# A change to a kernel

A Trainium2 kernel in raw Bass. Each change is traced through the code before it is run; then its result is given, and at the end why.

## The inputs

From the reference program:

~~~python
kernel_name = 'mk_adj_resnorm_d1_adj_128_1341cc'
_drawn_inputs = setup_inputs
def setup_inputs(seed: int = 0):
    np.random.seed(seed)
    _w = jnp.asarray
    def _rec_inputs():
        import jax
        import jax.numpy as jnp
        _gk = jax.random.key(seed)
        x = -0.000929 + 1 * jax.random.normal(jax.random.fold_in(_gk, 1), (8192, 128), jnp.float32)
        _a = jax.random.bernoulli(jax.random.fold_in(_gk, 2), 0.00390625, (8192, 8192))
        _a = jnp.logical_or(_a, jnp.swapaxes(_a, -1, -2))
        _a = jnp.logical_or(_a, jnp.eye(8192, dtype=bool))
        adj = _a.astype(jnp.int32)
        return x, adj
    x, adj = _rec_inputs()
    def _L0_gnn_setup():
        import jax, jax.numpy as jnp
        import numpy as np
        N = 8192
        IN = 128
        OUT = 128
        THR = 0.0001
        ALPHA = 0.2
        NEG = -1000000000.0
        key = jax.random.key(seed)
        k1, k2, k3, k4 = jax.random.split(key, 4)
        inp = jax.random.normal(k1, (N, IN), jnp.float32)
        W = jax.random.normal(k2, (IN, OUT), jnp.float32) * (1.414 * np.sqrt(2.0 / (IN + OUT)))
        a = jax.random.normal(k3, (2 * OUT, 1), jnp.float32) * (1.414 * np.sqrt(2.0 / (2 * OUT + 1)))
        adj = jax.random.randint(k4, (N, N), 0, 2, jnp.int32)
        return {'input': inp, 'W': W, 'a': a, 'adj': adj, 'M': N}
    _L0_gnn_all = _L0_gnn_setup()
    _L0_gnn_in = {k: v for k, v in _L0_gnn_all.items() if k in ('W', 'a', )}
    del _L0_gnn_all
    return {
        "x": x,
        "adj": adj,
        "L0_gnn_W": _L0_gnn_in["W"],
        "L0_gnn_a": _L0_gnn_in["a"],
    }
def setup_inputs(seed=0):
    import zlib
    import numpy as np
    out = dict(_drawn_inputs(seed))
    spreads = {}
    factors = {}
    for name, (base, spread) in spreads.items():
        noise = np.random.default_rng([zlib.crc32(name.encode()), seed]).standard_normal(out[name].shape)
        drawn = base * np.exp(spread * noise) if base else spread * noise
        out[name] = jnp.asarray(drawn.astype(out[name].dtype))
    for name, factor in factors.items():
        out[name] = (out[name] * factor).astype(out[name].dtype)
    return out
~~~

## The kernel

This version passes the check below. Lines that stand in the diff are not repeated here, as marked.

~~~python
# ... lines 1 to 7 stand in the diff
    AX = mybir.AxisListType
    N, F = x.shape
    P = 128
    NT = N // P
    CH = 2048
    NCH = N // CH
    GB = 8
    GC = GB * P
    NG = N // GC
    GPC = CH // GC
    NTR = 2
    AHEAD = 3
    NPT = 4
# ... lines 21 to 30 stand in the diff
    with ctx:
        def sb(name, shape, dt=fp32):
            return ctx.enter_context(nc.sbuf_tensor(name, shape, dt))
# ... lines 34 to 46 stand in the diff
        adj_sb = sb("adj_sb", [P, NCH, CH], i32)
# ... lines 48 to 65 stand in the diff
        e_neg = sb("e_neg", [P, 2, F])
        x_res = sb("x_res", [P, 2, F])
# ... lines 68 to 83 stand in the diff
        consts_ready = sem("consts_ready")
        weights_loaded = sem("weights_loaded")
        WT_done = sem("WT_done")
# ... lines 87 to 112 stand in the diff
        thr_done = sem("thr_done")
        tr_done = sem("tr_done")
        evac_done = sem("evac_done")
        mm_done = sem("mm_done")
        g_ready = sem("g_ready")
        neg_ready = sem("neg_ready")
        eneg_ready = sem("eneg_ready")
        xres_loaded = [sem(f"xres_loaded{i}") for i in range(2)]
        y_link = sem("y_link")
# ... lines 122 to 130 stand in the diff
            for semaphore, value in waits:
                eng.wait_ge(semaphore, value)
            eng.sem_inc(passed, 1)
        def slots(eng, slot, last_lag, ahead=0, head=4):
            def straight(k):
                slot(k, k % 2, lambda lag: 0 <= k - lag < NT)
            for k in range(head):
                straight(k)
            with eng.Fori(head // 2, NT // 2 - ahead) as i:
                for u in range(2):
                    slot(i * 2 + u, u, lambda lag: True)
            for k in range(NT - 2 * ahead, NT + last_lag):
                straight(k)
        @block.sync
        def _(sp):
# ... lines 146 to 201 stand in the diff
                if live(3):
                    j = k - 3
                    nc.gpsimd.tensor_scalar(elu[:, :], g_sb[:, v, :], 0.0, -1.0, ALU.max, ALU.add)\
                      .then_inc(y_link, 1)
                    pool.wait_ge(y_link, j * 2 + 1)
                    pool.wait_ge(eneg_ready, k - 2)
                    nc.gpsimd.tensor_tensor(elu[:, :], elu[:, :], e_neg[:, v, :], ALU.add)\
                      .then_inc(y_link, 1)
                    pool.wait_ge(y_link, j * 2 + 2)
                    if isinstance(k, int):
                        pool.wait_ge(xres_loaded[v], 16 * (j // 2 + 1))
                    else:
                        pool.wait_ge(xres_loaded[v], (j + (1 if u == 0 else 2)) * 8)
                    nc.gpsimd.tensor_tensor(y_sb[:, v, :], elu[:, :], x_res[:, v, :], ALU.add)\
# ... lines 216 to 265 stand in the diff
                for u in range(2):
                    first(i * 2 + u, u, False)
            def relu(k, u, c):
# ... lines 269 to 277 stand in the diff
                nc.scalar.activation(pc, pc, ACT.Exp, bias=shift[:, u:u + 1],
                                     accum_out=sum_c[:, u, c:c + 1]).then_inc(exp_done, 1)
            def evac(k, g):
                n = k * NG + g
                act.wait_ge(tr_done, n + 1)
# ... lines 283 to 288 stand in the diff
                    act.wait_ge(rowmax_ready, k + 1)
                    nc.scalar.mul(shift[:, u:u + 1], row_max[:, u:u + 1], -1.0).then_inc(shift_ready, 1)
                    act.wait_ge(shift_ready, k + 1)
                    exp(k, u, 0)
                for c in range(NCH):
                    if live(0) and c + 1 < NCH:
                        exp(k, u, c + 1)
                    if live(1):
                        for g in range(c * GPC, (c + 1) * GPC):
# ... lines 298 to 351 stand in the diff
                    for c in range(NCH):
# ... lines 353 to 358 stand in the diff
                            accum_out=n_inv[:, u, c:c + 1]).then_inc(adj_used, 1)
                        wait_apart(dve, (adj_used, n + 1), (relu_done, n + 1))
                        nc.vector.tensor_tensor_reduce(
                            out=p_sb[:, u, cols], in0=p_sb[:, u, cols], in1=w_sb[:, c % 2, :],
                            scale=BIG, scalar=-4.0 * BIG, op0=ALU.subtract, op1=ALU.max,
                            accum_out=max_c[:, u, c:c + 1]).then_inc(masked_ready, 1)
# ... lines 365 to 372 stand in the diff
                        nc.vector.scalar_tensor_tensor(out=pc, in0=pc, scalar=stats[:, v, 1:2], in1=pc,
                                                       op0=ALU.is_ge, op1=ALU.mult).then_inc(thr_done, 1)
                        if c == 0:
# ... lines 376 to 386 stand in the diff
                    if not isinstance(k, int) or k >= 4:
                        dve.wait_ge(y_link, (k - 3) * 2)
                    nc.vector.scalar_tensor_tensor(
# ... lines 390 to 434 stand in the diff
                    if g % GPC == 0:
                        pe.wait_ge(thr_done, k * NCH + (g // GPC + 1))
                    if not peeled or n >= NTR:
                        pe.wait_ge(evac_done, n + (1 - NTR))
                    for b in range(GB):
                        at = g * GC + b * P
                        last = nc.tensor.transpose(tr_ps[g % NTR][:, b * P:(b + 1) * P],
                                                   p_sb[:, u, at:at + P], ident[:, :])
                    last.then_inc(tr_done, 1)
                def products(g):
                    pe.wait_ge(evac_done, k * NG + (g + 1))
                    if g == 0 and (not peeled or k >= 2):
                        pe.wait_ge(g_ready, k - 1)
                    for b in range(GB):
                        j = g * GB + b
                        last = nc.tensor.matmul(acc_ps[u][:, 0:F], pT[:, g % NPT, b * P:(b + 1) * P],
                                                h_sb[:, j, :], start=(j == 0), stop=(j == NT - 1))
                    last.then_inc(mm_done, 1)
                for g in range(NG + AHEAD):
                    if g < NG:
                        transposes(g)
                    if g >= AHEAD:
                        products(g - AHEAD)
            for k in range(2):
                tile(k, k, True)
            with pe.Fori(1, NT // 2) as i:
                for u in range(2):
                    tile(i * 2 + u, u, False)
_INS = ["x", "adj", "L0_gnn_W", "L0_gnn_a"]
def kernel(**inputs):
    import numpy as _np
    import concourse.bacc as _bacc
    from concourse import mybir as _mybir
    from concourse.bass_utils import run_bass_kernel_spmd as _run
    nc = _bacc.Bacc("TRN2", target_bir_lowering=False, num_devices=1)
    arrays, args = {}, []
    for name in _INS:
        array = _np.ascontiguousarray(inputs[name])
        arrays[f"in_{name}"] = array
# ... lines 474 to 480 stand in the diff
~~~

## The check

Each version is built for the chip and then run in the instruction-level simulator with its race detector on. The run must end, and the outputs must be finite and agree with the reference within bounds. A version can fail by a data race, a semaphore race, a deadlock, NaN or inf, wrong values, a read of memory that it has not written, or a refusal by the build. The simulator fills memory that was never written with NaN and refuses most reads of bytes that still belong to an earlier tile. The race detector takes semaphore waits and drains, with what follows from them, as order. Queue order serves between TensorE's matmuls and transposes, except in the row-tile case below; on another engine it does not order a compute instruction's write after an earlier compute instruction's read, whatever the distance. It also counts as data races, when nothing orders them, two engines on one PSUM bank and 32-partition quadrant, reads included; two matmuls from different row tiles of one tiling mode into one bank and quadrant; and two Pool instructions in which different Q7 cores both read or both write the same 16 partitions, the cores being counted from each operand's start partition. A wait on an engine's compute instruction covers its earlier compute instructions. Most reads of SBUF or PSUM bytes last written under another tensor's name are refused, padding included.

## Change 1, to the kernel above

~~~diff
--- before.py
+++ after.py
@@ -1,7 +1,7 @@
 import concourse.bass as bass
 from concourse import mybir
 from contextlib import ExitStack
-def graph_attention_layer(nc, x, adj, W, a, out):
+def graph_attention_layer(nc, x, adj, W, a, q_dram, out):
     fp32, u8, i32 = mybir.dt.float32, mybir.dt.uint8, mybir.dt.int32
     ALU = mybir.AluOpType
     ACT = mybir.ActivationFunctionType
@@ -21,10 +21,12 @@
     XB = 4
     XC = XB * P
     NX = NT // XB
+    NL = 4
     ALPHA, THR, EPS = 0.2, 1e-4, 1e-5
     BIG = float(2 ** 60)
     x_tiles = x.rearrange("(t p) f -> t p f", p=P)
-    x_steps = x.rearrange("(s t p) f -> s p t f", t=XB, p=P)
+    x_loads = x.rearrange("(s t p) f -> s p t f", t=NT // NL, p=P)
+    q_flat = q_dram.rearrange("t p -> (t p)")
     adj_tiles = adj.rearrange("(t p) n -> t p n", p=P)
     out_tiles = out.rearrange("(t p) f -> t p f", p=P)
     ctx = ExitStack()
@@ -34,13 +36,11 @@
         def sem(name):
             return ctx.enter_context(nc.semaphore(name))
         ident = sb("ident", [P, P])
-        ones = sb("ones", [P, P])
+        ones = sb("ones", [1, P])
         W_sb = sb("W_sb", [P, F])
         WT_sb = sb("WT_sb", [P, P])
         a3 = sb("a3", [P, 3])
         Wa = sb("Wa", [P, 3])
-        Wdst = sb("Wdst", [P, P])
-        Wsum = sb("Wsum", [P, P])
         h_sb = sb("h_sb", [P, NT, F])
         s_col = sb("s_col", [P, NT, 3])
         q_row = sb("q_row", [P, N])
@@ -48,18 +48,20 @@
         w_sb = sb("w_sb", [P, 2, CH])
         p_sb = sb("p_sb", [P, 2, N])
         pT = sb("pT", [P, NPT, GC])
-        x_in = pT[:, 0, :].rearrange("p (s t f) -> p s t f", s=2, t=XB)
-        xT = pT[:, 1, :].rearrange("p (s c) -> p s c", s=2)
+        xT = pT[:, 0, :].rearrange("p (s c) -> p s c", s=2)
+        x_all = p_sb[:, 1, :].rearrange("p (t f) -> p t f", f=F)
         n_inv = sb("n_inv", [P, 2, NCH])
-        q_min = sb("q_min", [P, NX])
+        d_max = sb("d_max", [P, 2])
         K_sb = sb("K_sb", [P, 2])
+        q_col = sb("q_col", [P, NT])
+        qT_sb = sb("qT_sb", [NT, P])
         r_bias = sb("r_bias", [P, NT])
         max_c = sb("max_c", [P, 2, NCH])
         row_max = sb("row_max", [P, 2])
         shift = sb("shift", [P, 2])
-        dead_row = p_sb[:, 1, :]
         sum_c = sb("sum_c", [P, 2, NCH])
-        stats = sb("stats", [P, 2, 4])
+        stats = sb("stats", [P, 2, 3])
+        addends = sb("addends", [P, 2, 3, NCH])
         gate = sb("gate", [P, 2, 3])
         g_sb = sb("g_sb", [P, 2, F])
         neg = sb("neg", [P, 2, F])
@@ -68,16 +70,16 @@
         y_sb = sb("y_sb", [P, 2, F])
         elu = sb("elu", [P, F])
         moments = sb("moments", [P, 2, 6])
-        eps = sb("eps", [P, 1])
-        ln = sb("ln", [P, 2, 6])
-        rs = sb("rs", [P, 2, 3])
+        consts = sb("consts", [P, 4])
+        ln = sb("ln", [P, 2, 2])
+        rs = sb("rs", [P, 2, 7])
         o_sb = sb("o_sb", [P, 2, F])
         tr_ps = [ctx.enter_context(nc.psum_tensor(f"tr_ps{i}", [P, GC], fp32)) for i in range(NTR)]
         acc_ps = [ctx.enter_context(nc.psum_tensor(f"acc_ps{i}", [P, 512], fp32)) for i in range(2)]
-        h_ps = ctx.enter_context(nc.psum_tensor("h_ps", [P, 512], fp32))
-        s_ps = ctx.enter_context(nc.psum_tensor("s_ps", [P, 512], fp32))
-        xT_ps, d_ps = tr_ps[0][:, 0:512], tr_ps[0][:, 512:1024]
-        sum_ps = tr_ps[1][:, 0:512]
+        h_ps = [ctx.enter_context(nc.psum_tensor(f"h_ps{i}", [P, 512], fp32)) for i in range(2)]
+        xT_ps = [tr_ps[i][:, 0:512] for i in range(2)]
+        s_ps = [tr_ps[i][:, 512:512 + 3 * XB] for i in range(2)]
+        k_ps = acc_ps[1]
         w_ps = acc_ps[0]
         passed = sem("passed")
         consts_zeroed = sem("consts_zeroed")
@@ -87,26 +89,30 @@
         WT_copied = sem("WT_copied")
         Wa_done = sem("Wa_done")
         Wa_copied = sem("Wa_copied")
-        W_ready = sem("W_ready")
-        xin_loaded = [sem(f"xin_loaded{i}") for i in range(2)]
+        x_loaded = [sem(f"x_loaded{i}") for i in range(NL)]
         xT_done = sem("xT_done")
         xT_copied = sem("xT_copied")
         first_mm = sem("first_mm")
-        rows_copied = sem("rows_copied")
         h_copied = sem("h_copied")
         adj_loaded = [sem(f"adj_loaded{c}") for c in range(NCH)]
         adj_used = sem("adj_used")
         inv_ready = sem("inv_ready")
         masked_ready = sem("masked_ready")
         rowmax_ready = sem("rowmax_ready")
-        qmin_done = sem("qmin_done")
+        dmax_done = sem("dmax_done")
+        dmaxT_done = sem("dmaxT_done")
+        dtop_done = sem("dtop_done")
+        dtop_spread = sem("dtop_spread")
         K_ready = sem("K_ready")
-        q_ready = sem("q_ready")
+        q_link = sem("q_link")
+        qT_done = sem("qT_done")
+        qT_copied = sem("qT_copied")
+        q_stored = sem("q_stored")
+        q_loaded = [sem(f"q_loaded{c}") for c in range(NCH)]
         bias_ready = sem("bias_ready")
         shift_ready = sem("shift_ready")
         relu_done = sem("relu_done")
         exp_done = sem("exp_done")
-        stats_link = sem("stats_link")
         stats_ready = sem("stats_ready")
         gate_link = sem("gate_link")
         gate_ready = sem("gate_ready")
@@ -122,9 +128,9 @@
         y_ready = sem("y_ready")
         moments_ready = sem("moments_ready")
         var_ready = sem("var_ready")
-        log_ready = sem("log_ready")
+        root_link = sem("root_link")
         rs_ready = sem("rs_ready")
-        out_link = sem("out_link")
+        out_ready = sem("out_ready")
         out_stored = [sem(f"out_stored{i}") for i in range(2)]
         block = ctx.enter_context(nc.Block())
         def wait_apart(eng, *waits):
@@ -146,56 +152,54 @@
             sp.dma_start(W_sb[:, :], W).then_inc(weights_loaded, 16)
             sp.dma_start(a3[:, 0:1], a[0:F, :]).then_inc(weights_loaded, 16)
             sp.dma_start(a3[:, 1:2], a[F:2 * F, :]).then_inc(weights_loaded, 16)
-            for s in range(2):
-                sp.dma_start(x_in[:, s, :, :], x_steps[s]).then_inc(xin_loaded[s], 16)
+            for i in range(NL):
+                sp.dma_start(x_all[:, i * (NT // NL):(i + 1) * (NT // NL), :], x_loads[i])\
+                  .then_inc(x_loaded[i], 16)
             for c in range(NCH):
                 sp.dma_start(adj_sb[:, c, :], adj_tiles[0, :, c * CH:(c + 1) * CH])\
                   .then_inc(adj_loaded[c], 16)
-            with sp.Fori(1, NX // 2) as i:
-                for u in range(2):
-                    sp.wait_ge(xT_done, i * 2 + (u - 1))
-                    sp.dma_start(x_in[:, u, :, :], x_steps[bass.ds(i * 2 + u, 1)].rearrange("s p t f -> p (s t) f"))\
-                      .then_inc(xin_loaded[u], 16)
-            with sp.Fori(1, NT) as k:
+            sp.wait_ge(qT_copied, 1)
+            sp.dma_start(q_dram, qT_sb[:, :]).then_inc(q_stored, 16)
+            sp.wait_ge(q_stored, 16)
+            for c in range(NCH):
+                sp.dma_start(q_row[:, c * CH:(c + 1) * CH],
+                             q_flat[c * CH:(c + 1) * CH].partition_broadcast(P))\
+                  .then_inc(q_loaded[c], 16)
+            def slot(k, u, live):
+                v = 1 - u
                 for c in range(NCH):
-                    sp.wait_ge(adj_used, k * NCH + (c + 1 - NCH))
-                    sp.dma_start(adj_sb[:, c, :],
-                                 adj_tiles[bass.ds(k, 1), :, c * CH:(c + 1) * CH]
-                                 .rearrange("t p n -> (t p) n"))\
-                      .then_inc(adj_loaded[c], 16)
+                    if live(0) and not (isinstance(k, int) and k == 0):
+                        sp.wait_ge(adj_used, k * NCH + (c + 1 - NCH))
+                        sp.dma_start(adj_sb[:, c, :],
+                                     adj_tiles[bass.ds(k, 1), :, c * CH:(c + 1) * CH]
+                                     .rearrange("t p n -> (t p) n"))\
+                          .then_inc(adj_loaded[c], 16)
+                    if c == 0 and live(3):
+                        if not isinstance(k, int) or k >= 5:
+                            sp.wait_ge(y_ready, k - 4)
+                        sp.dma_start(x_res[:, v, :], x_tiles[bass.ds(k - 3, 1)]
+                                     .rearrange("t p f -> (t p) f")).then_inc(xres_loaded[v], 16)
+                    if c == 1 and live(6):
+                        sp.wait_ge(out_ready, k - 5)
+                        sp.dma_start(out_tiles[bass.ds(k - 6, 1)].rearrange("t p f -> (t p) f"),
+                                     o_sb[:, u, :]).then_inc(out_stored[u], 16)
+            slots(sp, slot, 6, head=6)
+            for u in range(2):
+                sp.wait_ge(out_stored[u], 16 * (NT // 2))
         @block.gpsimd
         def _(pool):
             nc.gpsimd.memset(ident[:, :], 0.0).then_inc(consts_zeroed, 1)
             nc.gpsimd.memset(ones[:, :], 1.0).then_inc(consts_ready, 1)
             nc.gpsimd.memset(a3[:, 2:3], 1.0).then_inc(consts_ready, 1)
-            nc.gpsimd.memset(eps[:, :], EPS).then_inc(consts_ready, 1)
+            for i, value in enumerate((EPS, -EPS / 2, 1.5, float(CH))):
+                nc.gpsimd.memset(consts[:, i:i + 1], value).then_inc(consts_ready, 1)
             pool.wait_ge(consts_zeroed, 1)
             nc.gpsimd.affine_select(out=ident[:, :], in_=ident[:, :], compare_op=ALU.not_equal,
                                     fill=1.0, base=0, pattern=[[-1, P]], channel_multiplier=1)\
               .then_inc(consts_ready, 1)
             def slot(k, u, live):
                 v = 1 - u
-                if live(0):
-                    pool.wait_ge(exp_done, (k + 1) * NCH)
-                    nc.gpsimd.tensor_tensor(sum_c[:, u, 0:2], sum_c[:, u, 0:2], sum_c[:, u, 2:4],
-                                            ALU.add).then_inc(stats_link, 1)
-                    nc.gpsimd.tensor_tensor(n_inv[:, u, 0:2], n_inv[:, u, 0:2], n_inv[:, u, 2:4],
-                                            ALU.add).then_inc(stats_link, 1)
-                    pool.wait_ge(stats_link, k * 4 + 2)
-                    nc.gpsimd.tensor_tensor(stats[:, u, 0:1], sum_c[:, u, 0:1], sum_c[:, u, 1:2],
-                                            ALU.add).then_inc(stats_link, 1)
-                    nc.gpsimd.tensor_tensor(stats[:, u, 2:3], n_inv[:, u, 0:1], n_inv[:, u, 1:2],
-                                            ALU.add).then_inc(stats_link, 1)
-                    wait_apart(pool, (stats_link, k * 4 + 4))
-                    nc.gpsimd.tensor_scalar(stats[:, u, 3:4], stats[:, u, 2:3], -1.0, float(N),
-                                            ALU.mult, ALU.add).then_inc(stats_ready, 1)
-                    nc.gpsimd.tensor_scalar(stats[:, u, 1:2], stats[:, u, 0:1], THR, 0.0,
-                                            ALU.mult, ALU.add).then_inc(stats_ready, 1)
                 if live(2):
-                    if not isinstance(k, int) or k >= 4:
-                        pool.wait_ge(y_ready, k - 3)
-                    pool.dma_start(x_res[:, u, :], x_tiles[bass.ds(k - 2, 1)]
-                                   .rearrange("t p f -> (t p) f")).then_inc(xres_loaded[u], 16)
                     wait_apart(pool, (g_ready, k - 1))
                     nc.gpsimd.tensor_scalar(neg[:, u, :], g_sb[:, u, :], 0.0, 0.0, ALU.min, ALU.add)\
                       .then_inc(neg_ready, 1)
@@ -216,50 +220,28 @@
                       .then_inc(y_ready, 1)
                 if live(4):
                     j = k - 4
-                    pool.wait_ge(rs_ready, k - 3)
-                    nc.gpsimd.tensor_tensor(ln[:, u, 2:3], rs[:, u, 1:2], rs[:, u, 1:2], ALU.mult)\
-                      .then_inc(out_link, 1)
-                    pool.wait_ge(out_link, j * 5 + 1)
-                    nc.gpsimd.tensor_tensor(ln[:, u, 3:4], ln[:, u, 2:3], rs[:, u, 2:3], ALU.mult)\
-                      .then_inc(out_link, 1)
-                    wait_apart(pool, (out_link, j * 5 + 2))
-                    nc.gpsimd.tensor_scalar(ln[:, u, 4:5], ln[:, u, 3:4], -0.5, 1.5,
-                                            ALU.mult, ALU.add).then_inc(out_link, 1)
-                    pool.wait_ge(out_link, j * 5 + 3)
-                    nc.gpsimd.tensor_tensor(ln[:, u, 5:6], ln[:, u, 4:5], rs[:, u, 1:2], ALU.mult)\
-                      .then_inc(out_link, 1)
                     if not isinstance(k, int):
-                        wait_apart(pool, (out_link, j * 5 + 4), (out_stored[u], (j - u) * 8))
+                        wait_apart(pool, (rs_ready, k - 3), (out_stored[u], (j - u) * 8))
                     else:
-                        pool.wait_ge(out_link, j * 5 + 4)
+                        pool.wait_ge(rs_ready, k - 3)
                         if j >= 2:
                             pool.wait_ge(out_stored[u], 16 * (j // 2))
-                    nc.gpsimd.tensor_scalar(o_sb[:, u, :], y_sb[:, u, :], ln[:, u, 0:1], ln[:, u, 5:6],
-                                            ALU.subtract, ALU.mult).then_inc(out_link, 1)
-                    pool.wait_ge(out_link, j * 5 + 5)
-                    pool.dma_start(out_tiles[bass.ds(j, 1)].rearrange("t p f -> (t p) f"),
-                                   o_sb[:, u, :]).then_inc(out_stored[u], 16)
+                    nc.gpsimd.tensor_scalar(o_sb[:, u, :], y_sb[:, u, :], ln[:, u, 0:1], rs[:, u, 6:7],
+                                            ALU.subtract, ALU.mult).then_inc(out_ready, 1)
             slots(pool, slot, 4, head=6)
-            for u in range(2):
-                pool.wait_ge(out_stored[u], 16 * (NT // 2))
         @block.scalar
         def _(act):
             nc.scalar.preload_act_table_set("natural_log_exp_and_others")
-            act.wait_ge(consts_ready, 4)
+            act.wait_ge(consts_ready, 7)
             act.wait_ge(WT_done, 1)
             nc.scalar.copy(WT_sb[:, :], w_ps[:, 0:P]).then_inc(WT_copied, 1)
             act.wait_ge(Wa_done, 1)
             nc.scalar.copy(Wa[:, :], w_ps[:, 128:131]).then_inc(Wa_copied, 1)
-            act.wait_ge(Wa_copied, 1)
-            nc.scalar.mul(Wdst[:, :], ones[:, :], Wa[:, 1:2]).then_inc(W_ready, 1)
-            nc.scalar.mul(Wsum[:, :], ones[:, :], Wa[:, 2:3]).then_inc(W_ready, 1)
             def first(s, u, peeled):
                 act.wait_ge(xT_done, s + 1)
                 if not peeled:
                     act.wait_ge(first_mm, s - 1)
-                nc.scalar.copy(xT[:, u, :], xT_ps).then_inc(xT_copied, 1)
-                act.wait_ge(first_mm, s + 1)
-                nc.scalar.mul(q_row[:, bass.ds(s * XC, XC)], d_ps, -ALPHA / BIG).then_inc(rows_copied, 1)
+                nc.scalar.copy(xT[:, u, :], xT_ps[u]).then_inc(xT_copied, 1)
             for s in range(2):
                 first(s, s, True)
             with act.Fori(1, NX // 2) as i:
@@ -269,9 +251,9 @@
                 nc.scalar.activation(p_sb[:, u, c * CH:(c + 1) * CH], q_row[:, c * CH:(c + 1) * CH],
                                      ACT.Relu, bias=r_bias[:, bass.ds(k, 1)],
                                      scale=-(1 - ALPHA) / ALPHA).then_inc(relu_done, 1)
-            act.wait_ge(q_ready, NCH)
             act.wait_ge(bias_ready, 1)
             for c in range(NCH):
+                act.wait_ge(q_loaded[c], 16)
                 relu(0, 0, c)
             def exp(k, u, c):
                 pc = p_sb[:, u, c * CH:(c + 1) * CH]
@@ -283,6 +265,11 @@
                 if not isinstance(n, int) or n >= NPT:
                     act.wait_ge(mm_done, n + (1 - NPT))
                 nc.scalar.copy(pT[:, g % NPT, :], tr_ps[g % NTR][:, :]).then_inc(evac_done, 1)
+            def root(u, to, values, function=ACT.Identity, **kw):
+                nc.scalar.activation(rs[:, u, to:to + 1], values, function, **kw).then_inc(root_link, 1)
+            def stat(u, to, values, **kw):
+                nc.scalar.activation(addends[:, u, to, :], values, ACT.Identity,
+                                     accum_out=stats[:, u, to:to + 1], **kw).then_inc(stats_ready, 1)
             def slot(k, u, live):
                 v = 1 - u
                 if live(0):
@@ -298,54 +285,70 @@
                             evac(k - 1, g)
                     if live(-1):
                         relu(k + 1, v, c)
+                    if c == 1 and live(4):
+                        act.wait_ge(var_ready, k - 3)
+                        root(u, 0, ln[:, u, 1:2], bias=consts[:, 0:1])
+                        root(u, 1, ln[:, u, 1:2], scale=-0.5, bias=consts[:, 1:2])
+                    if c == 2 and live(4):
+                        act.wait_ge(root_link, (k - 4) * 6 + 1)
+                        root(u, 2, rs[:, u, 0:1], ACT.Ln)
+                    if c == 3 and live(4):
+                        act.wait_ge(root_link, (k - 4) * 6 + 3)
+                        root(u, 3, rs[:, u, 2:3], ACT.Exp, scale=-0.5)
                 if live(3):
                     act.wait_ge(neg_ready, k - 2)
                     nc.scalar.activation(e_neg[:, v, :], neg[:, v, :], ACT.Exp).then_inc(eneg_ready, 1)
                 if live(4):
-                    act.wait_ge(var_ready, k - 3)
-                    nc.scalar.activation(rs[:, u, 2:3], ln[:, u, 1:2], ACT.Identity, bias=eps[:, :])\
-                      .then_inc(log_ready, 1)
-                    act.wait_ge(log_ready, (k - 4) * 2 + 1)
-                    nc.scalar.activation(rs[:, u, 0:1], rs[:, u, 2:3], ACT.Ln).then_inc(log_ready, 1)
-                    act.wait_ge(log_ready, (k - 3) * 2)
-                    nc.scalar.activation(rs[:, u, 1:2], rs[:, u, 0:1], ACT.Exp, scale=-0.5)\
-                      .then_inc(rs_ready, 1)
+                    act.wait_ge(root_link, (k - 4) * 6 + 4)
+                    root(u, 4, rs[:, u, 3:4], scale=rs[:, u, 3:4])
+                if live(0):
+                    act.wait_ge(exp_done, (k + 1) * NCH)
+                    stat(u, 0, sum_c[:, u, :])
+                    stat(u, 1, sum_c[:, u, :], scale=THR)
+                if live(4):
+                    act.wait_ge(root_link, (k - 4) * 6 + 5)
+                    root(u, 5, rs[:, u, 4:5], scale=rs[:, u, 1:2], bias=consts[:, 2:3])
+                if live(0):
+                    stat(u, 2, n_inv[:, u, :], scale=-1.0, bias=consts[:, 3:4])
+                if live(4):
+                    act.wait_ge(root_link, (k - 3) * 6)
+                    nc.scalar.activation(rs[:, u, 6:7], rs[:, u, 5:6], ACT.Identity,
+                                         scale=rs[:, u, 3:4]).then_inc(rs_ready, 1)
             slots(act, slot, 4, ahead=1)
         @block.vector
         def _(dve):
-            def first(s):
+            def first(s, u):
                 dve.wait_ge(first_mm, s + 1)
                 nc.vector.tensor_copy(h_sb[:, bass.ds(s * XB, XB), :],
-                                      h_ps[:, :].rearrange("p (t f) -> p t f", t=XB)).then_inc(h_copied, 1)
+                                      h_ps[u][:, :].rearrange("p (t f) -> p t f", t=XB)).then_inc(h_copied, 1)
                 nc.vector.tensor_copy(s_col[:, bass.ds(s * XB, XB), :],
-                                      s_ps[:, 0:3 * XB].rearrange("p (t f) -> p t f", t=XB))\
-                  .then_inc(h_copied, 1)
-                nc.vector.tensor_scalar(dead_row[:, bass.ds(s * XC, XC)], sum_ps, 0.0, None,
-                                        ALU.is_equal).then_inc(h_copied, 1)
-                dve.wait_ge(rows_copied, s + 1)
-                nc.vector.tensor_reduce(q_min[:, bass.ds(s, 1)], q_row[:, bass.ds(s * XC, XC)], AX.X,
-                                        ALU.min).then_inc(qmin_done, 1)
-            with dve.Fori(0, NX) as s:
-                first(s)
-            dve.wait_ge(qmin_done, NX)
-            nc.vector.tensor_reduce(K_sb[:, 1:2], q_min[:, :], AX.X, ALU.min).then_inc(K_ready, 1)
-            dve.wait_ge(K_ready, 1)
-            nc.vector.tensor_scalar(K_sb[:, 0:1], K_sb[:, 1:2], -1.0, None, ALU.mult).then_inc(K_ready, 1)
+                                      s_ps[u].rearrange("p (t f) -> p t f", t=XB)).then_inc(h_copied, 1)
+            with dve.Fori(0, NX // 2) as i:
+                for u in range(2):
+                    first(i * 2 + u, u)
+            dve.wait_ge(h_copied, NX * 2)
+            nc.vector.tensor_reduce(d_max[:, 0:1], s_col[:, :, 1:2].rearrange("p t a -> p (t a)"),
+                                    AX.X, ALU.max).then_inc(dmax_done, 1)
+            dve.wait_ge(dmaxT_done, 1)
+            nc.vector.tensor_reduce(d_max[0:1, 1:2], k_ps[0:1, 0:P], AX.X, ALU.max).then_inc(dtop_done, 1)
+            dve.wait_ge(dtop_spread, 1)
+            nc.vector.tensor_scalar(K_sb[:, 0:1], k_ps[:, P:P + 1], ALPHA / BIG, None, ALU.mult)\
+              .then_inc(K_ready, 1)
+            nc.vector.tensor_scalar(K_sb[:, 1:2], k_ps[:, P:P + 1], (1 - ALPHA) / BIG, None, ALU.mult)\
+              .then_inc(K_ready, 1)
             dve.wait_ge(K_ready, 2)
-            nc.vector.tensor_scalar(K_sb[:, 1:2], K_sb[:, 0:1], (1 - ALPHA) / ALPHA, None,
-                                    ALU.mult).then_inc(K_ready, 1)
-            dve.wait_ge(h_copied, NX * 3)
-            for c in range(NCH):
-                cols = slice(c * CH, (c + 1) * CH)
-                nc.vector.scalar_tensor_tensor(out=q_row[:, cols], in0=q_row[:, cols],
-                                               scalar=K_sb[:, 0:1], in1=dead_row[:, cols],
-                                               op0=ALU.add, op1=ALU.max).then_inc(q_ready, 1)
-            dve.wait_ge(K_ready, 3)
+            nc.vector.tensor_scalar(q_col[:, :], s_col[:, :, 1:2].rearrange("p t a -> p (t a)"),
+                                    -ALPHA / BIG, K_sb[:, 0:1], ALU.mult, ALU.add).then_inc(q_link, 1)
+            dve.wait_ge(q_link, 1)
+            nc.vector.scalar_tensor_tensor(out=q_col[:, :],
+                                           in0=s_col[:, :, 2:3].rearrange("p t a -> p (t a)"),
+                                           scalar=0.0, in1=q_col[:, :],
+                                           op0=ALU.is_equal, op1=ALU.max).then_inc(q_link, 1)
             nc.vector.tensor_scalar(r_bias[:, :], s_col[:, :, 0:1].rearrange("p t a -> p (t a)"),
                                     (1 - ALPHA) / BIG, K_sb[:, 1:2], ALU.mult, ALU.add)\
               .then_inc(bias_ready, 1)
-            dve.wait_ge(q_ready, NCH)
-            dve.wait_ge(bias_ready, 1)
+            dve.wait_ge(qT_done, 1)
+            nc.vector.tensor_copy(qT_sb[:, :], k_ps[0:NT, 2 * P:3 * P]).then_inc(qT_copied, 1)
             def slot(k, u, live):
                 v = 1 - u
                 if live(0):
@@ -353,6 +356,8 @@
                         n = k * NCH + c
                         cols = slice(c * CH, (c + 1) * CH)
                         dve.wait_ge(adj_loaded[c], (k + 1) * 16)
+                        if isinstance(k, int) and k == 0:
+                            dve.wait_ge(q_loaded[c], 16)
                         nc.vector.scalar_tensor_tensor(
                             out=w_sb[:, c % 2, :], in0=adj_sb[:, c, :], scalar=0.0,
                             in1=q_row[:, cols], op0=ALU.is_le, op1=ALU.max,
@@ -365,8 +370,11 @@
                     dve.wait_ge(masked_ready, (k + 1) * NCH)
                     nc.vector.tensor_reduce(row_max[:, u:u + 1], max_c[:, u, :], AX.X, ALU.max)\
                       .then_inc(rowmax_ready, 1)
+                if live(4):
+                    dve.wait_ge(y_ready, k - 3)
+                    nc.vector.bn_stats(moments[:, u, :], y_sb[:, u, :]).then_inc(moments_ready, 1)
                 if live(1):
-                    dve.wait_ge(stats_ready, k * 2)
+                    dve.wait_ge(stats_ready, k * 3)
                     nc.vector.reciprocal(gate[:, v, 0:1], stats[:, v, 0:1]).then_inc(gate_link, 1)
                     for c in range(NCH):
                         pc = p_sb[:, v, c * CH:(c + 1) * CH]
@@ -376,11 +384,14 @@
                             dve.wait_ge(gate_link, k * 2 - 1)
                             nc.vector.scalar_tensor_tensor(
                                 out=gate[:, v, 1:2], in0=gate[:, v, 0:1], scalar=THR,
-                                in1=stats[:, v, 3:4], op0=ALU.is_gt, op1=ALU.mult).then_inc(gate_link, 1)
+                                in1=stats[:, v, 2:3], op0=ALU.is_gt, op1=ALU.mult).then_inc(gate_link, 1)
                         if c == 1:
                             dve.wait_ge(gate_link, k * 2)
                             nc.vector.tensor_tensor(gate[:, v, 2:3], gate[:, v, 1:2], gate[:, v, 0:1],
                                                     ALU.mult).then_inc(gate_ready, 1)
+                if live(4):
+                    wait_apart(dve, (moments_ready, k - 3))
+                    nc.vector.bn_aggr(ln[:, u, 0:2], moments[:, u, :]).then_inc(var_ready, 1)
                 if live(2):
                     dve.wait_ge(mm_done, (k - 1) * NG)
                     dve.wait_ge(gate_ready, k - 1)
@@ -390,45 +401,55 @@
                         out=g_sb[:, u, :], in0=acc_ps[u][:, 0:F], scalar=gate[:, u, 2:3],
                         in1=h_sb[:, bass.ds(k - 2, 1), :].rearrange("p a f -> p (a f)"),
                         op0=ALU.mult, op1=ALU.add).then_inc(g_ready, 1)
-                if live(4):
-                    dve.wait_ge(y_ready, k - 3)
-                    nc.vector.bn_stats(moments[:, u, :], y_sb[:, u, :]).then_inc(moments_ready, 1)
-                    wait_apart(dve, (moments_ready, k - 3))
-                    nc.vector.bn_aggr(ln[:, u, 0:2], moments[:, u, :]).then_inc(var_ready, 1)
             slots(dve, slot, 4)
         @block.tensor
         def _(pe):
-            pe.wait_ge(consts_ready, 4)
+            pe.wait_ge(consts_ready, 7)
             pe.wait_ge(weights_loaded, 48)
             nc.tensor.transpose(w_ps[:, 0:P], W_sb[:, :], ident[:, :]).then_inc(WT_done, 1)
             pe.wait_ge(WT_copied, 1)
             nc.tensor.matmul(w_ps[:, 128:131], WT_sb[:, :], a3[:, :], start=True, stop=True)\
               .then_inc(Wa_done, 1)
-            pe.wait_ge(W_ready, 2)
-            def first(s, u, peeled):
-                pe.wait_ge(xin_loaded[u], 16 if peeled else (s - u) * 8 + 16)
-                if not peeled or s >= 1:
+            pe.wait_ge(Wa_copied, 1)
+            def turn(s, u):
+                if not isinstance(s, int) or s >= 2:
+                    pe.wait_ge(xT_copied, s - 1)
+                for t in range(XB):
+                    last = nc.tensor.transpose(xT_ps[u][:, t * P:(t + 1) * P],
+                                               x_all[:, bass.ds(s * XB + t, 1), :]
+                                               .rearrange("p t f -> p (t f)"), ident[:, :])
+                last.then_inc(xT_done, 1)
+                if not isinstance(s, int) or s >= 1:
                     pe.wait_ge(xT_copied, s)
-                for t in range(XB):
-                    last = nc.tensor.transpose(xT_ps[:, t * P:(t + 1) * P], x_in[:, u, t, :], ident[:, :])
-                last.then_inc(xT_done, 1)
-                pe.wait_ge(xT_copied, s + 1)
-                if not peeled or s >= 1:
-                    pe.wait_ge(rows_copied, s)
-                    pe.wait_ge(h_copied, s * 3)
+                    if not isinstance(s, int) or s >= 3:
+                        pe.wait_ge(h_copied, (s - 2) * 2)
+                    products_of_x(1 - u)
+            def products_of_x(u):
                 for t in range(XB):
                     xt = xT[:, u, t * P:(t + 1) * P]
-                    nc.tensor.matmul(h_ps[:, t * P:(t + 1) * P], xt, W_sb[:, :], start=True, stop=True)
-                    nc.tensor.matmul(s_ps[:, 3 * t:3 * t + 3], xt, Wa[:, :], start=True, stop=True)
-                nc.tensor.matmul(sum_ps, Wsum[:, :], xT[:, u, :], start=True, stop=True)
-                nc.tensor.matmul(d_ps, Wdst[:, :], xT[:, u, :], start=True, stop=True).then_inc(first_mm, 1)
-            for s in range(2):
-                first(s, s, True)
-            with pe.Fori(1, NX // 2) as i:
-                for u in range(2):
-                    first(i * 2 + u, u, False)
-            pe.wait_ge(h_copied, NX * 3)
-            pe.wait_ge(rows_copied, NX)
+                    nc.tensor.matmul(h_ps[u][:, t * P:(t + 1) * P], xt, W_sb[:, :], start=True, stop=True)
+                    last = nc.tensor.matmul(s_ps[u][:, 3 * t:3 * t + 3], xt, Wa[:, :],
+                                            start=True, stop=True)
+                last.then_inc(first_mm, 1)
+            pe.wait_ge(x_loaded[0], 16)
+            for s in range(NX // NL):
+                turn(s, s % 2)
+            for i_load in range(1, NL):
+                pe.wait_ge(x_loaded[i_load], 16)
+                per = NX // NL // 2
+                with pe.Fori(i_load * per, (i_load + 1) * per) as i:
+                    for u in range(2):
+                        turn(i * 2 + u, u)
+            pe.wait_ge(xT_copied, NX)
+            pe.wait_ge(h_copied, (NX - 2) * 2)
+            products_of_x((NX - 1) % 2)
+            pe.wait_ge(dmax_done, 1)
+            nc.tensor.transpose(k_ps[0:1, 0:P], d_max[:, 0:1], ident[:, :]).then_inc(dmaxT_done, 1)
+            pe.wait_ge(dtop_done, 1)
+            nc.tensor.matmul(k_ps[:, P:P + 1], ones[:, :], d_max[0:1, 1:2], start=True, stop=True)\
+              .then_inc(dtop_spread, 1)
+            pe.wait_ge(q_link, 2)
+            nc.tensor.transpose(k_ps[0:NT, 2 * P:3 * P], q_col[:, :], ident[:, :]).then_inc(qT_done, 1)
             def tile(k, u, peeled):
                 def transposes(g):
                     n = k * NG + g
@@ -474,7 +495,8 @@
         args.append(nc.dram_tensor(f"in_{name}", array.shape, _mybir.dt.from_np(array.dtype),
                                    kind="ExternalInput").ap())
     shape = inputs["x"].shape
+    q_dram = nc.dram_tensor("q_dram", (shape[0] // 128, 128), _mybir.dt.float32).ap()
     out = nc.dram_tensor("out_dram", shape, _mybir.dt.float32, kind="ExternalOutput").ap()
-    graph_attention_layer(nc, *args, out)
+    graph_attention_layer(nc, *args, q_dram, out)
     r = _run(nc, [arrays], core_ids=[0])
     return r.results[0]["out_dram"]
~~~

### Trace

1. Inventory, in diff order.
- Signature, views: `q_dram` is added; `x_loads` is four [128,16,128] loads (NL=4); `q_flat` is 8192 long.
- SBUF: `ones` shrinks to [1,P]. `Wdst`, `Wsum`, `q_min`, `eps` and `dead_row` go. `xT` moves to `pT[:, 0]`, `x_all` is a view of `p_sb[:, 1]`. `d_max`, `q_col`, `qT_sb`, `addends`, `consts` are new; `rs` grows to 7 columns.
- PSUM: `h_ps` becomes two banks, `s_ps` and `xT_ps` live in `tr_ps`, `k_ps` is `acc_ps[1]`.
- Semaphores: `x_loaded`, `dmax_done`, `dmaxT_done`, `dtop_*`, `q_link`, `qT_*`, `q_stored`, `q_loaded`, `root_link`, `out_ready`.
- SP takes over x_res loads and output stores in `slot`.
- Pool loses the statistics and the Newton step.
- ACT gains `stat` and `root`.
- DVE gets a new prologue; bn_stats and bn_aggr move.
- PE gets `turn`, `products_of_x` and three K operations.
- The host adds the DRAM tensor.

2. Space and banks. PSUM is 2×2 + 2 + 2 = 8 banks. SBUF loses over 1 KiB (`Wdst`, `Wsum`, `q_min`) and gains under 1 KiB, so it does not grow. `xT_ps[u]` is the lower bank of `tr_ps[u]`, `s_ps[u]` the upper one at columns 512..523. An ACT read of xT_ps and a DVE read of s_ps therefore use different banks.

3. PE prologue, by hand. s=0: transposes into tr_ps[0], no products. s=1: transposes into tr_ps[1], `wait_ge(xT_copied, 1)`, products of step 0 into h_ps[0]. s=2: waits xT_copied 1 (copy 0 has read xT_ps[0]), transposes, waits 2, products of step 1. s=3: waits xT_copied 2, transposes, waits 3 and `h_copied >= 2`, so both step-0 reads of h_ps[0] and s_ps[0] are done before step 2 overwrites them. Loops: per=2, so i runs 2..3, 4..5, 6..7, giving s=4..15. At s=9, h_copied 14 covers steps 0..6, and step 8 reuses step 6's bank. After the loops: xT_copied 16, h_copied 28 covers step 13, and step 15 goes to index 1. Counts match.

4. ACT's `first`: may it overwrite xT too early? For s=2 it waits first_mm 1, raised by step 0's products in turn(1). For s=15 it waits 14, raised by step 13's products in turn(14). No cycle exists, since copy s needs products only up to s-2.

5. x_all shares p_sb[:,1]. Its first overwrite is relu(1,1,c) in ACT slot 0. ACT has waited `xT_done >= 16` in first(15), after which no transpose reads x. `relu(0,0,c)` touches slot 0 only. The first evac writes pT[:,0], where xT was; it follows tr_done, a later PE instruction than step 15's products.

6. K chain. DVE waits h_copied 32 and reduces into d_max[:,0]. PE transposes [128,1] to k_ps[0:1,0:128]. DVE reduces to d_max[0:1,1:2] after dmaxT_done. PE multiplies ones [1,128] by [1,1] into k_ps[:,128] after dtop_done. DVE reads after dtop_spread. PE next writes k_ps[0:64,256:384] after `q_link >= 2`, later than both DVE reads of the bank; DVE copies it after qT_done. Every PE/DVE pair on this bank is ordered. Tile 1's products reuse acc_ps[1] only after thr_done, later on DVE.

7. Values. K0 = ALPHA·dmax/BIG, K1 = (1-ALPHA)·dmax/BIG, the same as before. q_col = -ALPHA·d/BIG + K0, maxed with (sum == 0). s_col column 2 is x·(W·1), the quantity sum_ps held. qT[t,p] lands at t·128+p, the node order. A rounding difference in K of order 1e-7 is harmless.

8. q through DRAM. SP waits qT_copied 1, stores, waits q_stored 16, then loads four chunks on separate semaphores. ACT waits each q_loaded before relu(0,0,c); DVE waits at k=0, always an int since head=4. The DRAM read after write is ordered by the full count.

9. Constants. Pool raises consts_ready for ones, a3, four consts and affine_select: 7. PE and ACT wait 7.

10. Statistics. ACT waits exp_done (k+1)·4 before reading sum_c. n_inv came from DVE before rowmax_ready k+1, already waited. stat 2 sums 2048 - n_inv over four chunks: 8192 - sum. stats_ready rises 3 per tile and DVE waits k·3. Can ACT overwrite stats while DVE reads tile k-2? rowmax_ready k+1 follows all of DVE slot k-1. Can DVE overwrite n_inv at k? Slot k-1 waited stats_ready (k-1)·3, past tile k-2. For sum_c and addends, the ACT write at k follows rowmax_ready, which follows that same wait.

11. root chain for j=k-4. Increments: rs0, rs1 (2), rs2 (3), rs3 (4), rs4 (5), rs5 (6). Waits 6j+1, 6j+3, 6j+4, 6j+5 and 6(j+1) each cover the operand read next. The result is y·(1.5 - 0.5(var+eps)y²), as before.

12. Reuse of rs, ln and moments two slots later. DVE slot k waits y_ready k-3, from Pool slot k-1; Pool slot k-2 had waited rs_ready for tile k-6 and used ln and rs6. That covers the ACT reads, Pool's read and the old bn_aggr. ACT's writes follow var_ready k-3, so they inherit it. At k=4 and 5 the slots are fresh.

13. Pool no longer waits for its own output op. It reads y_sb in slot k-1, and slot k rewrites the same half. Between them stands `wait_ge(y_link, j * 2 + 1)` on the elu instruction issued after that read, so the wait covers it. The RAW from y to the output op is covered through rs_ready.

14. SP. k=3 and 4 load x_res for tiles 0 and 1; k=5 waits y_ready 1 before tile 2 reuses half 0. Mid trip k=10: waits y_ready 6 (tile 5) and loads tile 7 into the same half. Output at k=10: out_ready 5 means tile 4, half 0. Pool for tile j=6 waits out_stored[0] (6-0)·8 = 48, three stores (0, 2, 4). The last trip, k=69, stores tile 63. Finals are 512 each. No two stores of one semaphore are in flight together, since Pool waited before producing the next.

15. Deadlock? ACT slot k, c==1, waits var_ready k-3, which needs DVE slot k through its thresholds. Those need relu(k) (ACT slot k-1), stats_ready 3k (ACT slot k-1), y_ready k-3 (Pool slot k-1, fed by ACT slot k-1 and SP slot k-1) and adj tile k. SP slot k needs y_ready k-4, adj_used of slot k-1 and out_ready k-5 (Pool slot k-2). Nothing needs ACT slot k. The tail slots 64..67 hold the same relation.

16. Legality. Pool touches no PSUM, and every transpose has matching fp32 shapes. The pointer scale and bias on ACTIVATE are allowed operands. `dram_tensor` without `kind` rests on a builder default that no printed line shows.

17. Weighing. No fault was found. The riskiest new access is x_all under p_sb[:,1] against relu(1,...), closed by `act.wait_ge(xT_done, s + 1)` at s=15; next is Pool's y_sb rewrite, closed by the y_link wait. The forecast is that the version should pass, with a small remainder for builder behaviour.

Verdict before the run: it passes the check (chance of passing: 87 in 100).

### Result

The version was refused by the build.

~~~text
AssertionError: a register-held lhsT / LDWEIGHTS address is not supported with float32 operands
  line 500, in kernel: graph_attention_layer(nc, *args, q_dram, out)
  line 405, in graph_attention_layer: @block.tensor
  line 442, in _: turn(i * 2 + u, u)
  line 418, in turn: last = nc.tensor.transpose(xT_ps[u][:, t * P:(t + 1) * P],
~~~

## Trying a fix

The build refuses a float32 stationary operand whose address sits in a register. Line 442 of the message is `turn(i * 2 + u, u)`, inside `pe.Fori`, and line 418 is the transpose in `turn`. Its input `x_all[:, bass.ds(s * XB + t, 1), :]` is the lhsT, so its offset depends on the loop register. The four straight calls before the loops use integer `s` and were accepted. Before the change the input was `x_in[:, u, t, :]`, with fixed offsets; the resident `x_all` made the offset vary. A repair must give every transpose an immediate address while x stays resident. Writing steps 4 to 15 out as Python integers does this without another copy or buffer. The other PE operands, in `products_of_x`, the K chain and `tile`, have fixed offsets for each `u`, so they need no edit.

~~~diff
--- before.py
+++ after.py
@@ -437,8 +437,7 @@
             for i_load in range(1, NL):
                 pe.wait_ge(x_loaded[i_load], 16)
-                per = NX // NL // 2
-                with pe.Fori(i_load * per, (i_load + 1) * per) as i:
-                    for u in range(2):
-                        turn(i * 2 + u, u)
+                per = NX // NL
+                for s in range(i_load * per, (i_load + 1) * per):
+                    turn(s, s % 2)
             pe.wait_ge(xT_copied, NX)
             pe.wait_ge(h_copied, (NX - 2) * 2)
~~~

`per` becomes 4, so the three groups run steps 4..7, 8..11 and 12..15 with the same alternating half. Integer `s` at 3 or above takes every wait that the register form took, with equal counts, and `bass.ds` already accepted integers in steps 0 to 3. Memory use is unchanged; only more PE instructions are emitted. The remaining risk is a fault after this point, in the small K matmul, the q round trip or the main loop, which the refused build never reached. Chance of passing: 85 in 100.

The patched version failed with a data race.

~~~text
RaceCondition: Single-core race (core 0)
WRITE(elu) without proper synchronization with prior op READ(elu) which is Pool instruction #327, but this WRITE is only synchronized with Pool instructions through #326.
Prior Instruction I-378 :  PL TensorTensor wait:S[xres_loaded0]>=512 out=[dt.float32@y_sb_set:[[256, 128], [1, 128]]] in=[dt.float32@elu_set:[[128, 128], [1, 128]], dt.float32@x_res_set:[[256, 128], [1, 128]]] op=AluOpType.add  update:S[y_ready]++1
Current Instruction I-382 :  PL TensorScalarPtr out=[dt.float32@elu_set:[[128, 128], [1, 128]]] in=[dt.float32@g_sb_set+128:[[256, 128], [1, 128]], 0, -1] op0=AluOpType.max reverse0=False op1=AluOpType.add reverse1=False apply_transpose=False is_tensor_scalar_addr=False is_scalar_tensor_tensor=False is_tensor_tensor_scan=False negate_second_output=False  update:S[y_link]++1
~~~

### A second try, on top of the first

The refusal of the register-held lhsT is gone; a fault behind it now shows. Pool reads `elu` in the y_sb add that waits `xres_loaded0 >= 512`. That is 16·(62/2+1), so tile 62 in slot 65. Slot 66 rewrites `elu` from `g_sb+128`, tile 63, and is ordered only through #326, while the read is #327. The removed `out_link` waits after that add had covered it. In slots 4 to 65, DVE waits `y_ready` k-3 before raising g_ready k-1, for which Pool waits in `live(2)`; slot 66 has no `live(2)`. The rewrite needs a wait for the previous add, y_ready k-3. The straight slots take an integer wait there, while the loop keeps the order through g_ready. Step 13's y_link wait covers y_sb, but comes after the `elu` write.

~~~diff
--- before.py
+++ after.py
@@ -206,4 +206,6 @@
                 if live(3):
                     j = k - 3
+                    if isinstance(k, int) and k >= 4:
+                        pool.wait_ge(y_ready, k - 3)
                     nc.gpsimd.tensor_scalar(elu[:, :], g_sb[:, v, :], 0.0, -1.0, ALU.max, ALU.add)\
                       .then_inc(y_link, 1)
~~~

In slot 66 the wait is for `y_ready` 63, raised by tile 62's add, which is exactly the reader named. Pool issued that add earlier and raises the next count only after the wait, so neither a deadlock nor a miscount arises. Slots 4, 5, 64 and 65 repeat an order that already holds. The run had reached the last tile, so what remains is the closing stores, another uncovered reuse in the tail, and the comparison of values. Chance of passing: 90 in 100.

The patched version passed the check.

The run confirms that straight prologue steps build and that the `y_ready` wait removes the reported race; the patched version was not run on a chip. Together the edits cure both faults. The first gives up the runtime loop over x steps 4 to 15. In the second, only slot 66 lacked the order, so the waits in slots 4, 5, 64 and 65 add none.

## Why change 1 failed

Two rules decide the case. The build, by its own message, refuses a TensorE stationary operand in float32 at a register-held address. By the Trainium skill's page on TensorE, a transpose computes `in.T @ identity`, so its data takes the place of lhsT. The check adds that, outside TensorE, queue order does not order a compute instruction's write after an earlier compute instruction's read. `x_in[:, u, t, :]` and Pool's `pool.wait_ge(out_link, j * 5 + 1)` had kept these lines safe.

On a chip. The build refuses this version, so no program exists and nothing reaches a chip.

The trace in hindsight. Step 16 went wrong: "every transpose has matching fp32 shapes". It checked shapes and assumed that an fp32 transpose may take its data at a register offset. Step 3 ran the loop for counts only. The printed code showed the novelty: `bass.ds` in a TensorE data operand, where the main loop uses static `p_sb[:, u, at:at + P]`.

Step 13 followed `y_sb` but not `elu`, another buffer that the removed `out_link` waits protected, and step 17 then found no fault. No step took `elu` into the tail, where `live(2)` is false at k=66. What slot 65 waits for after its `y_sb` addition, `rs_ready` 62 (tile 61) and `out_stored[1]` 480 (stores up to tile 59), does not cover that addition. The first run confirmed the race, which the build's refusal had hidden; the patched version passes.

To carry over. When a change makes a TensorE transpose or lhsT operand in a runtime loop depend on the loop register, check the operand's dtype, since the build refuses this for float32. When waits are removed, list every buffer they protected and test the tail trips, where other stages no longer supply waits.
